# A change to a kernel

A Trainium2 kernel in raw Bass. Each change is traced through the code before it is run; then its result is given, and at the end why.

## The inputs

From the reference program:

~~~python
kernel_name = 'mk_gnn_preln_d4_gnn_r32_a43a1d'
~~~

The reference program's inputs, by name, type and shape:

~~~text
x: float32 [3125, 128]
src: int32 [53125]
dst: int32 [53125]
edge_type_50: int32 [53125]
L0_gnn_W_l: float32 [128, 128]
L0_gnn_b_l: float32 [128]
L0_gnn_W_r: float32 [128, 128]
L0_gnn_gamma: float32 [128]
L0_gnn_beta: float32 [128]
L1_gnn_W1: float32 [4, 128, 128]
L1_gnn_W2: float32 [4, 128, 128]
L1_gnn_Wroot: float32 [4, 128, 128]
L1_gnn_broot: float32 [4, 128]
L1_gnn_Wd: float32 [128, 4]
L2_gnn_Wl1: float32 [128, 128]
L2_gnn_bl1: float32 [128]
L2_gnn_Wr1: float32 [128, 128]
L2_gnn_Wl2: float32 [128, 128]
L2_gnn_bl2: float32 [128]
L2_gnn_Wr2: float32 [128, 128]
L2_gnn_bn_gamma: float32 [128]
L2_gnn_bn_beta: float32 [128]
L2_gnn_bn_mean: float32 [128]
L2_gnn_bn_var: float32 [128]
L3_gnn_bases: float32 [4, 128, 128]
L3_gnn_comps: float32 [50, 4]
L3_gnn_alpha: float32 [50, 1]
~~~

## The kernel

This version passes the check below. Parts that the changes do not touch are left out, as marked.

~~~python
import concourse.bass as bass
from concourse import mybir
from contextlib import ExitStack
F32 = mybir.dt.float32
BF16 = mybir.dt.bfloat16
F16 = mybir.dt.float16
I32 = mybir.dt.int32
ALU = mybir.AluOpType
ACT = mybir.ActivationFunctionType
AX = mybir.AxisListType
N = 3125
D = 128
E = 53125
B = 125
NB = N // B
TC = E // B
ET = 128
TILES = (E + NB * ET) // ET
REC = 6
SC = 17
# ... lines 21 to 23 left out
WC = TC // WCH
NREL = 50
NBAS = 4
BANK = 512
CH = [(c, min(BANK, N - c)) for c in range(0, N, BANK)]
AW = N + 1
XF = NB * D
BN_EPS = 1e-5
GS = 8
MID = 1562
def chainer(eng, s):
    n = [0]
    def link(ins):
        n[0] += 1
        ins.then_inc(s, 1)
        eng.wait_ge(s, n[0])
    return link
def build(nc, x, src, dst, etype, table, wmat, wcol, wrow, out):
    ctx = ExitStack()
    with ctx:
        def sb(name, shape, dt):
            return ctx.enter_context(nc.sbuf_tensor(name, shape, dt))
        def sem(name):
            return ctx.enter_context(nc.semaphore(name))
# ... lines 48 to 55 left out
        A = sb("A", [128, NB * AW], F16)
        R1 = sb("R1", [128, XF], F32)
        R2 = sb("R2", [128, XF], F32)
        P = sb("P", [128, 3 * XF], BF16)
        W = sb("W", [128, 12 * D], F32)
        ident = sb("ident", [128, 128], F32)
        iota = W[:, 0:128]
# ... lines 63 to 68 left out
        small = sb("small", [128, 160], F32)
        atb = sb("atb", [128, 3 * 500 + 126], F16)
        ones16 = sb("ones16", [128, 128], BF16)
        PS = ctx.enter_context(nc.psum_tensor("PS", [128, 8 * BANK], F32))
# ... lines 73 to 78 left out
        def carve(n):
            at[0] += n
            return AF[:, at[0] - n:at[0]]
# ... lines 82 to 103 left out
        with nc.Block() as block:
            @block.sync
            def _(sp):
                for k, a in enumerate((src, dst, etype)):
                    sp.dma_start(e_i[0:B, k * TC:(k + 1) * TC], a.rearrange("(p t) -> p t", t=TC)).then_inc(s_i, 16)
                sp.dma_start(tab[0:B, :], table[0:1, :].broadcast_to((B, NREL * 5))).then_inc(s_tab, 16)
                sp.dma_start(nodes(R1), rows(x)).then_inc(s_x0, 16)
                sp.wait_ge(s_fill, 3)
                sp.dma_start(d_list.rearrange("(p j) r -> p (j r)", p=ET), fills[:, :]).then_inc(s_filled, 16)
                sp.wait_ge(s_filled, 16)
            @block.gpsimd
            def _(pool):
                nc.gpsimd.iota(iota[:, :], [[1, 128]], base=0, channel_multiplier=0,
                               allow_small_or_imprecise_dtypes=True).then_inc(s_iota, 1)
                nc.gpsimd.iota(icol[:, :], [[0, 1]], base=0, channel_multiplier=1,
                               allow_small_or_imprecise_dtypes=True).then_inc(s_iota, 1)
                nc.gpsimd.memset(fills[:, :], 0.0).then_inc(s_fill, 1)
                pool.wait_ge(s_fill, 1)
                nc.gpsimd.memset(fills.rearrange("p (j r) -> p j r", r=REC)[:, :, 1:2], 200.0).then_inc(s_fill, 1)
                nc.gpsimd.memset(ones16[:, :], 1.0).then_inc(s_fill, 1)
            @block.vector
            def _(dve):
# ... lines 126 to 151 left out
                v.tensor_tensor(Hv, hif[f, :].unsqueeze(2).broadcast_to((B, TC, NB)),
                                iota[f, 0:NB].unsqueeze(1).broadcast_to((B, TC, NB)), ALU.is_equal).then_inc(s_H, 1)
# ... lines 154 to 173 left out
                for c in range(STEPS):
# ... lines 175 to 177 left out
                    ins = v.tensor_tensor(r, ps, incl[:, c * SC:(c + 1) * SC, :], ALU.add)
# ... lines 179 to 205 left out
            def _(act):
                TOTv = TOT[0:B, :].rearrange("p (b t) -> p t b", b=NB)
                for c in range(STEPS):
                    act.wait_ge(s_tot, c + 1)
                    ps = PS[0:B, (c % 4) * BANK:(c % 4) * BANK + SC * NB].rearrange("p (t b) -> p t b", b=NB)
                    nc.scalar.copy(TOTv[:, c * SC:(c + 1) * SC, :], ps).then_inc(s_tote, 1)
        s_w, s_ring, s_sa, s_sb2, s_step, s_v2, s_var, s_std, s_h0 = (
            sem(n) for n in ("weights_ready", "ring_ready", "scattered_a", "scattered_b", "scatter_step", "vec2", "var_ready", "std_ready", "h0_out"))
        s_acc = sem("weight_step")
        def layernorm(dve, link, s_var, s_std):
# ... lines 216 to 224 left out
            v.tensor_scalar(var, var, 1.0 / D, 1e-5, ALU.mult, ALU.add).then_inc(s_var, 1)
# ... lines 226 to 242 left out
        with nc.Block() as block:
            @block.vector
            def _(dve):
                v = nc.vector
                recv = rec[0:B, :].rearrange("p (t r) -> p t r", r=REC)
                for c in range(WCH):
                    tc = typf[0:B, c * WC:(c + 1) * WC]
                    with dve.Fori(0, NREL) as r:
                        base = 2 * NREL * c
                        v.tensor_scalar(mask[0:B, 0:WC], tc, iota[0:B, bass.ds(r, 1)], None, ALU.is_equal).then_inc(s_acc, 1)
                        dve.wait_ge(s_acc, r * 2 + (base + 1))
                        for b in range(NBAS):
                            w = recv[:, c * WC:(c + 1) * WC, 2 + b]
                            ins = v.scalar_tensor_tensor(w, mask[0:B, 0:WC], tab[0:B, bass.ds(r * NBAS + b, 1)], w, ALU.mult, ALU.add)
                        ins.then_inc(s_acc, 1)
                        dve.wait_ge(s_acc, r * 2 + (base + 2))
                    dve.sem_inc(s_w, 1)
                link = chainer(dve, s_v2)
# ... lines 261 to 263 left out
                dve.sem_inc(s_w, 1)
            @block.sync
            def _(sp):
                sp.wait_ge(s_w, WCH + 1)
                sp.dma_start(rows(d_h), nodes(R1)).then_inc(s_h0, 16)
                sp.wait_ge(s_h0, 16)
            @block.scalar
            def _(act):
                def fill_ring(i, first, half):
                    lo, hi = (0, SCA) if half == 0 else (SCA, SC)
                    if not first:
                        act.wait_ge((s_sa, s_sb2)[half], i * (16 * (hi - lo)))
                    nc.scalar.copy(posring[0:B, lo:hi], posi[0:B, bass.ds(i * SC + lo, hi - lo)])
                    nc.scalar.copy(recring[0:B, lo * REC:hi * REC],
                                   rec[0:B, bass.ds(i * (SC * REC) + lo * REC, (hi - lo) * REC)]).then_inc(s_ring, 1)
                per = STEPS // WCH
                for c in range(WCH):
# ... lines 281 to 283 left out
                        fill_ring(0, True, 1)
                    with act.Fori(max(c * per, 1), (c + 1) * per) as i:
                        fill_ring(i, False, 0)
                        fill_ring(i, False, 1)
                act_sqrt(act, s_var, s_std)
            @block.gpsimd
            def _(pool):
                with pool.Fori(0, STEPS) as i:
                    for k in range(SC):
                        if k in (0, SCA):
                            pool.wait_ge(s_ring, i * 2 + (1 if k == 0 else 2))
                            pool.sem_inc(s_step, 1)
                        pool.indirect_dma_start(
                            d_list[:, :], bass.IndirectOffsetOnAxis(ap=posring[0:B, k:k + 1], axis=0),
# ... lines 298 to 313 stand in the diff
                sp.dma_start(staged[:, :], d_list.rearrange("(p j) r -> p (j r)", p=ET)).then_inc(s_l, 16)
            @block.gpsimd
            def _(pool):
                nc.gpsimd.iota(inode[:, :], [[1, AW]], base=-MID, channel_multiplier=0,
                               allow_small_or_imprecise_dtypes=True).then_inc(s_cons, 1)
                nc.gpsimd.memset(zero16[:, :], 0.0).then_inc(s_cons, 1)
# ... lines 320 to 370 stand in the diff
            def _(pe):
                def row(b, first, last):
                    for c, w in CH:
                        mm = nc.tensor.matmul(PS[:, c:c + w], ones16[0:B, :], A[0:B, bass.ds(b * AW + c, w)], start=first, stop=last)
                    return mm
                row(0, True, False)
                with pe.Fori(1, NB - 1) as b:
                    row(b, False, False)
                row(NB - 1, False, True).then_inc(s_cd, 1)
            @block.vector
            def _(dve):
# ... lines 382 to 388 stand in the diff
                v.tensor_scalar(pos, cs, 0.0, None, ALU.is_gt).then_inc(s_c4, 1)
                dve.wait_ge(s_a4, 1)
                dve.wait_ge(s_c4, 1)
                link(v.reciprocal(dinv[0:B, :], dinv[0:B, :]))
                link(v.tensor_tensor(dinv[0:B, :], dinv[0:B, :], pos, ALU.mult))
                dve.wait_ge(s_cd, 1)
                for c, w in CH:
                    v.tensor_scalar(R1[0:1, c:c + w], PS[0:1, c:c + w], 1.0, None, ALU.max)
                    ins = v.tensor_scalar(R2[0:1, c:c + w], PS[0:1, c:c + w], 1.0, None, ALU.min)
                link(ins)
                v.reciprocal(R1[0:1, 0:N], R1[0:1, 0:N]).then_inc(s_c4, 1)
            @block.scalar
            def _(act):
                act.wait_ge(s_c4, 1)
                nc.scalar.activation(dinv[0:B, :], small[0:B, 0:NB], ACT.Sqrt).then_inc(s_a4, 1)
            @block.sync
            def _(sp):
                sp.wait_ge(s_c4, 2)
                sp.dma_start(d_invs.rearrange("b p -> p b"), small[0:B, NB:2 * NB],
                             allow_slow_non_contiguous=True).then_inc(s_st4, 16)
                sp.dma_start(d_invd, R1[0:1, 0:N]).then_inc(s_st4, 16)
                sp.dma_start(d_ind, R2[0:1, 0:N]).then_inc(s_st4, 16)
                sp.wait_ge(s_st4, 48)
# ... lines 412 to 414 left out
        def load_and_transpose(tag, h_src, w_src, nw):
            s_hin, s_win, s_t, s_te = (sem(f"{n}_{tag}") for n in ("h_in", "w_in", "hT_psum", "hT_sbuf"))
            with nc.Block() as block:
                @block.sync
                def _(sp):
                    if h_src is not None:
                        sp.dma_start(nodes(R1), rows(h_src)).then_inc(s_hin, 16)
                    if nw:
                        sp.dma_start(W[:, 0:nw], w_src).then_inc(s_win, 16)
                        sp.wait_ge(s_win, 16)
                @block.tensor
                def _(pe):
                    if h_src is not None:
                        pe.wait_ge(s_hin, 16)
                    for g, n in GROUPS:
                        for b in range(g, g + n):
                            t = nc.tensor.transpose(PS[:, g // GB * BANK + (b - g) * B:g // GB * BANK + (b - g + 1) * B],
                                                    nodes(R1)[:, b, :], ident[0:B, 0:B])
                        t.then_inc(s_t, 1)
                @block.scalar
                def _(act):
                    for k, (g, n) in enumerate(GROUPS):
                        act.wait_ge(s_t, k + 1)
                        nc.scalar.copy(R2[:, g * B:(g + n) * B], PS[:, k * BANK:k * BANK + n * B]).then_inc(s_te, 1)
                    act.wait_ge(s_te, len(GROUPS))
        def aggregate(tag):
            s_inv, s_m, s_me = (sem(f"{n}_{tag}") for n in ("inv_in", "sum_psum", "mean_ready"))
            with nc.Block() as block:
                @block.sync
                def _(sp):
                    sp.dma_start(R1[:, 0:N], d_invd.broadcast_to((128, N))).then_inc(s_inv, 16)
                @block.tensor
                def _(pe):
                    def row(b, first, last):
                        for p in range(3):
                            for c, w in CH:
                                mm = nc.tensor.matmul(PS[:, c:c + w], P[0:B, bass.ds(b * D + p * XF, D)],
# ... lines 452 to 459 left out
                def _(dve):
                    dve.wait_ge(s_inv, 16)
                    dve.wait_ge(s_m, 1)
                    for c, w in CH:
                        nc.vector.tensor_tensor(R1[:, c:c + w], PS[:, c:c + w], R1[:, c:c + w], ALU.mult).then_inc(s_me, 1)
                    dve.wait_ge(s_me, len(CH))
# ... lines 466 to 468 left out
        s_c0, s_p0, s_e0, s_v0, s_var0, s_std0, s_hn, s_t0, s_x1i, s_x1, s_x1o, s_ln1, s_lv1, s_ls1 = (
            sem(n) for n in ("cols_in", "lin_psum", "lin_sbuf", "vec5", "bn_var", "bn_std", "bn_done", "y0_psum", "x_again",
                             "x1_ready", "x1_out", "ln1_chain", "ln1_var", "ln1_std"))
        with nc.Block() as block:
            @block.sync
            def _(sp):
                sp.dma_start(cols[:, 0:8], wcol).then_inc(s_c0, 16)
                sp.wait_ge(s_p0, len(CH))
                sp.dma_start(nodes(R1), rows(x)).then_inc(s_x1i, 16)
                sp.wait_ge(s_x1, 1)
                sp.dma_start(rows(d_x), nodes(R1)).then_inc(s_x1o, 16)
            @block.tensor
            def _(pe):
                for c, w in CH:
                    nc.tensor.matmul(PS[:, c:c + w], W[:, 0:D], R1[:, c:c + w], start=True, stop=False)
                    nc.tensor.matmul(PS[:, c:c + w], W[:, D:2 * D], R2[:, c:c + w], start=False, stop=True).then_inc(s_p0, 1)
                pe.wait_ge(s_hn, 1)
                for g, n in GROUPS:
                    for b in range(g, g + n):
                        t = nc.tensor.transpose(PS[0:B, g // GB * BANK + (b - g) * D:g // GB * BANK + (b - g + 1) * D],
                                                PF[:, b * B:(b + 1) * B], ident[:, :])
                    t.then_inc(s_t0, 1)
            @block.scalar
            def _(act):
                act.wait_ge(s_c0, 16)
                for k, (c, w) in enumerate(CH):
                    act.wait_ge(s_p0, k + 1)
                    nc.scalar.activation(PF[:, c:c + w], PS[:, c:c + w], ACT.Identity, bias=cols[:, 0:1]).then_inc(s_e0, 1)
                act.wait_ge(s_var0, 1)
                nc.scalar.activation(cols[:, 9:10], cols[:, 9:10], ACT.Sqrt).then_inc(s_std0, 1)
                act_sqrt(act, s_lv1, s_ls1)
            @block.vector
            def _(dve):
                v = nc.vector
                link = chainer(dve, s_v0)
                dve.wait_ge(s_e0, len(CH))
# ... lines 505 to 510 left out
                v.tensor_scalar(cols[:, 9:10], cols[:, 9:10], 1.0 / N, BN_EPS, ALU.mult, ALU.add).then_inc(s_var0, 1)
# ... lines 512 to 517 left out
                dve.sem_inc(s_hn, 1)
# ... lines 519 to 523 left out
                dve.sem_inc(s_x1, 1)
# ... lines 525 to 535 left out
        s_id16 = sem("ident16_made")
        for q0, groups in SETS:
            s_at, s_ate, s_m2, s_i2, s_m2e, s_atu = (
                sem(f"{n}_{q0}") for n in ("at_psum", "at_sbuf", "sum2_psum", "inv2_in", "mean2", "at_used"))
            Q = len(groups)
            with nc.Block() as block:
                @block.tensor
                def _(pe):
# ... lines 544 to 549 left out
                    def products(db, q, first, last):
                        for k in range(3):
                            mm = nc.tensor.matmul(PS[:, q * BANK:q * BANK + groups[q][1] * B], P[0:B, bass.ds(db * D + k * XF, D)],
# ... lines 553 to 584 left out
                def _(dve):
                    if not q0:
                        nc.vector.tensor_copy(ident16, ident[:, :]).then_inc(s_id16, 1)
                    dve.wait_ge(s_atu, NB * Q)
                    if q0:
                        nc.vector.tensor_copy(PF[:, 0:3 * GB * B], hold).then_inc(s_m2e, 1)
                    for q, (g, n) in enumerate(groups):
                        d = hold[:, q * GB * B:q * GB * B + n * B] if not q0 else PF[:, g * B:(g + n) * B]
                        nc.vector.tensor_copy(d, PS[:, q * BANK:q * BANK + n * B]).then_inc(s_m2e, 1)
                    dve.wait_ge(s_m2e, len(groups) + (1 if q0 else 0))
        s_i2, s_w2, s_m3 = sem("inv_src_in"), sem("weights1_in"), sem("mean2_ready")
        inv2 = atb[:, 0:1600].bitcast(F32)
        with nc.Block() as block:
            @block.sync
            def _(sp):
                sp.dma_start(W[:, :], wmat[:, 2 * D:14 * D]).then_inc(s_w2, 16)
                for k, (c, w) in enumerate(MCH):
                    if k:
                        sp.wait_ge(s_m3, k)
                    sp.dma_start(inv2[:, 0:w], d_invs_row[:, c:c + w].broadcast_to((128, w))).then_inc(s_i2, 16)
                sp.wait_ge(s_w2, 16)
            @block.vector
            def _(dve):
                for k, (c, w) in enumerate(MCH):
                    dve.wait_ge(s_i2, 16 * (k + 1))
                    nc.vector.tensor_tensor(PF[:, c:c + w], PF[:, c:c + w], inv2[:, 0:w], ALU.mult).then_inc(s_m3, 1)
                dve.wait_ge(s_m3, len(MCH))
# ... lines 612 to 617 left out
        s_b1, s_lg, s_cx, s_ce, s_z, s_zr, s_xi, s_zs, s_xo, s_v6, s_zf = (
            sem(n) for n in ("bias1_in", "logits_psum", "logits_ready", "coef_exp", "z_psum", "z_ready", "xb_in", "z_scaled",
                             "xb_out", "vec6", "coef_ready"))
        s_xs, s_xd = sem("xb_sum"), sem("z_add")
        with nc.Block() as block:
            @block.sync
            def _(sp):
                sp.dma_start(brb, wrow[0:1, 0:512].broadcast_to((B, 512))).then_inc(s_b1, 16)
                sp.dma_start(wd[:, :], wmat[:, 20 * D:20 * D + NBAS]).then_inc(s_b1, 16)
                def body(b, first):
                    if not first:
                        sp.wait_ge(s_xs, b)
                        sp.dma_start(rows(d_x)[:, bass.ds(b - 1, 1), :], xb[0:B, 0:D].unsqueeze(1)).then_inc(s_xo, 16)
                        sp.wait_ge(s_xo, b * 16)
                    sp.dma_start(xb[0:B, 0:D].unsqueeze(1), rows(d_x)[:, bass.ds(b, 1), :]).then_inc(s_xi, 16)
# ... lines 633 to 639 left out
            def _(pe):
                pe.wait_ge(s_b1, 32)
                for b in range(NB):
                    mm = nc.tensor.matmul(PS[0:B, 7 * BANK + b * NBAS:7 * BANK + (b + 1) * NBAS], R2[:, b * B:(b + 1) * B], wd[:, :],
                                          start=True, stop=True)
                mm.then_inc(s_lg, 1)
                pe.sem_inc(s_zf, 2)
                for b in range(NB):
                    pe.wait_ge(s_zf, b + 1)
                    for m, t in enumerate((R2, R1, PF)):
                        mm = nc.tensor.matmul(PS[0:B, b % 2 * BANK:(b % 2 + 1) * BANK], t[:, b * B:(b + 1) * B],
                                              W[:, m * 512:(m + 1) * 512], start=m == 0, stop=m == 2)
                    mm.then_inc(s_z, 1)
            @block.vector
            def _(dve):
# ... lines 655 to 662 left out
                v.tensor_tensor(lg, lg, bc, ALU.subtract).then_inc(s_cx, 1)
# ... lines 664 to 667 left out
                dve.sem_inc(s_cx, 1)
                dve.wait_ge(s_b1, 32)
                acc = small[0:B, NB:NB + D]
                def one(b, k):
                    dve.wait_ge(s_z, b + 1)
                    v.tensor_tensor(zb, PS[0:B, k * BANK:(k + 1) * BANK], brb, ALU.add).then_inc(s_zr, 1)
                    dve.wait_ge(s_zs, b + 1)
                    v.tensor_reduce(acc, zb.rearrange("p (k d) -> p d k", k=NBAS), AX.X, ALU.add).then_inc(s_xd, 1)
# ... lines 676 to 683 left out
            def _(act):
# ... lines 685 to 687 left out
                with act.Fori(0, NB) as b:
                    act.wait_ge(s_zr, b + 1)
                    act.sem_inc(s_zf, 1)
                    for k in range(NBAS):
                        ins = nc.scalar.activation(zb[:, k * D:(k + 1) * D], zb[:, k * D:(k + 1) * D], ACT.Relu,
                                                   scale=coef[0:B, bass.ds(b * NBAS + k, 1)])
                    ins.then_inc(s_zs, 1)
        def norm_layer(tag):
            s_x, s_c, s_lv, s_ls = (sem(f"{n}_{tag}") for n in ("x_in", "chain", "ln_var", "ln_std"))
            with nc.Block() as block:
                @block.sync
                def _(sp):
                    sp.dma_start(nodes(R1), rows(d_x)).then_inc(s_x, 16)
                @block.vector
                def _(dve):
                    dve.wait_ge(s_x, 16)
                    link = chainer(dve, s_c)
                    layernorm(dve, link, s_lv, s_ls)
                    split(link)
                @block.scalar
                def _(act):
                    act_sqrt(act, s_lv, s_ls)
# ... lines 710 to 712 left out
        s_c7, s_v7, s_s7, s_p7, s_h2, s_x7, s_n7, s_r7, s_o7 = (
            sem(n) for n in ("l2_in", "vec7", "bn2_std", "y2_psum", "h2_ready", "x2_in", "norm2", "norm_root", "x3_out"))
        with nc.Block() as block:
            @block.sync
            def _(sp):
                sp.dma_start(PF[:, 0:N], d_ind.broadcast_to((128, N))).then_inc(s_c7, 16)
                sp.dma_start(PF[0:B, F0:F0 + D], wrow[0:1, 512:640].broadcast_to((B, D))).then_inc(s_c7, 16)
                sp.wait_ge(s_p7, 1)
                sp.dma_start(nodes(R1), rows(d_x)).then_inc(s_x7, 16)
                sp.wait_ge(s_n7, 2)
                sp.dma_start(rows(d_x), nodes(R1)).then_inc(s_o7, 16)
                sp.wait_ge(s_o7, 16)
            @block.vector
            def _(dve):
# ... lines 727 to 735 left out
                link(v.tensor_scalar(R2[:, 0:N], R2[:, 0:N], sc, sh, ALU.mult, ALU.add))
                dve.wait_ge(s_c7, 32)
                link(v.tensor_scalar(PF[:, 0:N], PF[:, 0:N], sh, None, ALU.mult))
                link(v.scalar_tensor_tensor(R1[:, 0:N], R1[:, 0:N], sc, PF[:, 0:N], ALU.mult, ALU.add))
                dve.sem_inc(s_h2, 1)
# ... lines 741 to 743 left out
                for k, (g, n) in enumerate(GROUPS):
                    link(v.tensor_tensor(y[:, g:g + n, :], PS[0:B, k * BANK:k * BANK + n * D].rearrange("p (b d) -> p b d", b=n),
                                         blb.unsqueeze(1).broadcast_to((B, n, D)), ALU.add))
                link(v.tensor_tensor(nodes(R2), y, y, ALU.mult))
                nrm = small[0:B, 0:NB]
                v.tensor_reduce(nrm, nodes(R2), AX.X, ALU.add).then_inc(s_n7, 1)
# ... lines 750 to 752 left out
                link(v.tensor_tensor(y, y, nrm.unsqueeze(2).broadcast_to((B, NB, D)), ALU.mult))
                dve.wait_ge(s_x7, 16)
                link(v.tensor_tensor(nodes(R1), nodes(R1), y, ALU.add))
                dve.sem_inc(s_n7, 1)
            @block.scalar
            def _(act):
                act.wait_ge(s_h2, 1)
                nc.scalar.activation(cols[:, 10:11], cols[:, 10:11], ACT.Sqrt).then_inc(s_s7, 1)
                act.wait_ge(s_n7, 1)
                nc.scalar.activation(small[0:B, 0:NB], small[0:B, 0:NB], ACT.Sqrt).then_inc(s_r7, 1)
            @block.tensor
            def _(pe):
                pe.wait_ge(s_h2, 2)
                for b in range(NB):
                    o = PS[0:B, b // GB * BANK + b % GB * D:b // GB * BANK + (b % GB + 1) * D]
                    nc.tensor.matmul(o, R1[:, b * B:(b + 1) * B], W[:, 0:D], start=True, stop=False)
                    mm = nc.tensor.matmul(o, R2[:, b * B:(b + 1) * B], W[:, D:2 * D], start=False, stop=True)
                mm.then_inc(s_p7, 1)
        at[0] = 0
        lst = carve(TILES * REC)
        xs = carve(XF)
        G = carve(GS * D)
# ... lines 775 to 780 stand in the diff
        jfirst = carve(TILES)
        tile_f = carve(TILES)
        tile_at = carve(TILES).bitcast(I32)
        jcmp = carve(TILES * NB)
        startf = carve(NB)
        WB = carve(NBAS * D)
        s_l8, s_x8, s_v8, s_lv8, s_ls8, s_h8, s_h8o, s_w8, s_j8 = (
            sem(n) for n in ("list_again", "x3_in", "vec8", "ln3_var", "ln3_std", "h3_ready", "h3_out", "bases_in", "tile_iota"))
        with nc.Block() as block:
            @block.sync
            def _(sp):
                sp.dma_start(nodes(R1), rows(d_x)).then_inc(s_x8, 16)
                sp.dma_start(xs[0:B, :].rearrange("p (b d) -> p b d", b=NB), rows(d_x)).then_inc(s_x8, 16)
                sp.dma_start(lst[:, :], d_list.rearrange("(p j) r -> p (j r)", p=ET)).then_inc(s_l8, 16)
                sp.dma_start(WB[:, :], wmat[:, 16 * D:20 * D]).then_inc(s_w8, 16)
                sp.wait_ge(s_h8, 1)
                sp.dma_start(rows(d_h), nodes(R1)).then_inc(s_h8o, 16)
                sp.wait_ge(s_h8o, 16)
                sp.wait_ge(s_l8, 16)
                sp.wait_ge(s_w8, 16)
            @block.vector
            def _(dve):
                link = chainer(dve, s_v8)
                v = nc.vector
                dve.wait_ge(s_j8, 2)
                z = slice(0, 1)
                cmp3 = jcmp[z, :].rearrange("p (j b) -> p j b", b=NB)
                jb = jrow[z, :].unsqueeze(2).broadcast_to((1, TILES, NB))
                link(v.tensor_copy(startf[z, :], starts[z, 0:NB]))
                sbv = startf[z, :].unsqueeze(1).broadcast_to((1, TILES, NB))
                link(v.tensor_tensor(cmp3, jb, sbv, ALU.is_equal))
                link(v.tensor_reduce(jfirst[z, :], cmp3, AX.X, ALU.add))
                link(v.tensor_tensor(cmp3, jb, sbv, ALU.is_ge))
                link(v.tensor_reduce(tile_f[z, :], cmp3, AX.X, ALU.add))
# ... lines 815 to 818 left out
                link(v.tensor_scalar(jrow[z, :], jrow[z, :], -5.0, None, ALU.add))
                link(v.tensor_tensor(jrow[z, :], jrow[z, :], jfirst[z, :], ALU.mult))
                link(v.tensor_scalar(jrow[z, :], jrow[z, :], 5.0, 32.0, ALU.add, ALU.mult))
                link(v.tensor_tensor(jrow[z, :], jrow[z, :], tile_f[z, :], ALU.add))
                link(v.tensor_copy(tile_at[z, :], jrow[z, :]))
                dve.wait_ge(s_x8, 32)
                layernorm(dve, link, s_lv8, s_ls8)
                link(nc.vector.tensor_tensor(nodes(R1), nodes(R1), dinv[0:B, :].unsqueeze(2).broadcast_to((B, NB, D)), ALU.mult))
                dve.sem_inc(s_h8, 1)
            @block.scalar
            def _(act):
                act_sqrt(act, s_lv8, s_ls8)
            @block.gpsimd
            def _(pool):
                nc.gpsimd.iota(iota, [[1, 128]], base=0, channel_multiplier=0,
# ... lines 834 to 841 stand in the diff
        OS = 4
        with nc.Block() as block:
            @block.gpsimd
            def _(pool):
                with pool.Fori(0, TILES // GS) as i:
                    for k in range(GS):
                        if k % 4 == 0:
                            pool.wait_ge(s_ix[k // 4], i * 16 + 16)
                            pool.sem_inc(s_st8, 1)
                        pool.wait_ge(s_gf, i * GS + (k + 1))
                        pool.sem_inc(s_st8, 1)
                        pool.indirect_dma_start(G[:, k * D:(k + 1) * D], None, d_h[:, :],
                                                bass.IndirectOffsetOnAxis(ap=ixr[:, k:k + 1], axis=0)).then_inc(s_g[k], 16)
            @block.sync
            def _(sp):
                sp.wait_ge(s_idx, 1)
                def body(i, first):
                    for q in range(2):
                        if not first:
                            for k in range(4 * q, 4 * q + 4):
                                sp.wait_ge(s_g[k], i * 16)
                        sp.dma_start(ixr[:, 4 * q:4 * q + 4], idx_i[:, bass.ds(i * GS + 4 * q, 4)]).then_inc(s_ix[q], 16)
                body(0, True)
                with sp.Fori(1, TILES // GS) as i:
                    body(i, False)
                sp.wait_ge(s_ye8, len(GROUPS))
                sp.dma_start(rows(out), xs[0:B, :].rearrange("p (b d) -> p b d", b=NB)).then_inc(s_o8, 16)
                sp.wait_ge(s_o8, 16)
# ... lines 870 to 876 stand in the diff
            @block.vector
            def _(dve):
                v = nc.vector
                v.tensor_copy(idx_i[:, :], lst.rearrange("p (j r) -> p j r", r=REC)[:, :, 0]).then_inc(s_idx, 1)
# ... lines 881 to 887 stand in the diff
                        ins.then_inc(s_oh8, 1)
                for k, (g, n) in enumerate(GROUPS):
                    dve.wait_ge(s_y8, k + 1)
                    for b in range(g, g + n):
                        o = xs[0:B, b * D:(b + 1) * D]
                        ins = v.scalar_tensor_tensor(o, PS[0:B, k * BANK + (b - g) * D:k * BANK + (b - g + 1) * D],
                                                     dinv[0:B, b:b + 1], o, ALU.mult, ALU.add)
                    ins.then_inc(s_ye8, 1)
            @block.tensor
            def _(pe):
                pe.sem_inc(s_gf, GS)
                pe.sem_inc(s_tev, 4)
                with pe.Fori(0, TILES // GS) as i:
                    for k in range(GS):
                        where = pe.value_load(tile_at[0:1, bass.ds(i * GS + k, 1)], min_val=0, max_val=5 * 32 + NB - 1)
# ... lines 903 to 909 stand in the diff
                                         skip_group_check=True).then_inc(s_gf, 1)
                pe.wait_ge(s_tev, NB + 4)
                for k, (g, n) in enumerate(GROUPS):
                    for b in range(g, g + n):
                        for m in range(NBAS):
                            mm = nc.tensor.matmul(PS[0:B, k * BANK + (b - g) * D:k * BANK + (b - g + 1) * D],
                                                  T[:, b * LHW + m * B:b * LHW + (m + 1) * B], WB[:, m * D:(m + 1) * D],
                                                  start=m == 0, stop=m == NBAS - 1)
                    mm.then_inc(s_y8, 1)
def kernel(x, src, dst, edge_type_50, L0_gnn_W_l, L0_gnn_b_l, L0_gnn_W_r, L0_gnn_gamma, L0_gnn_beta, L1_gnn_W1, L1_gnn_W2,
           L1_gnn_Wroot, L1_gnn_broot, L1_gnn_Wd, L2_gnn_Wl1, L2_gnn_bl1, L2_gnn_Wr1, L2_gnn_Wl2, L2_gnn_bl2, L2_gnn_Wr2,
           L2_gnn_bn_gamma, L2_gnn_bn_beta, L2_gnn_bn_mean, L2_gnn_bn_var, L3_gnn_bases, L3_gnn_comps, L3_gnn_alpha):
    import numpy as _np
    import concourse.bacc as _bacc
# ... lines 924 to 939 left out
    o = nc.dram_tensor("out_x", (N, D), F32, kind="ExternalOutput").ap()
# ... lines 941 to 943 left out
~~~

## The check

Each version is built for the chip and then run in the instruction-level simulator with its race detector on. The run must end, and the outputs must be finite and agree with the reference within bounds. A version can fail by a data race, a semaphore race, a deadlock, NaN or inf, wrong values, a read of memory that it has not written, or a refusal by the build. The simulator fills memory that was never written with NaN and refuses most reads of bytes that still belong to an earlier tile.

## Change 1, to the kernel above

~~~diff
--- before.py
+++ after.py
@@ -298,16 +298,25 @@
                             recring[0:B, k * REC:(k + 1) * REC], None).then_inc(s_sa if k < SCA else s_sb2, 16)
                 pool.wait_ge(s_sa, 16 * SCA * STEPS)
                 pool.wait_ge(s_sb2, 16 * (SC - SCA) * STEPS)
+        WIN = 2 * BANK
         OH = R2[:, :].bitcast(F16)
         OHW = XF
         inode = R1[:, 0:AW // 2].bitcast(F16)
         dstl = R1[:, 1600:1600 + TILES]
         lol = R1[:, 2100:2100 + TILES]
+        dloc = R1[:, 2540:2540 + TILES]
+        csum = R1[:, 2990:2990 + 2 * NB]
         loh = atb
-        csum = R1[:, 2600:2600 + NB * len(CH)]
+        atw = atb[:, 0:1600].bitcast(F32)
+        win = atw[:, 300:300 + TILES].bitcast(I32)
+        winb = OH[0:1, 0:TILES]
+        bad = R2[:, 1000:1000 + TILES]
+        scr = R2[:, 1500:1500 + TILES]
+        badsum = R2[:, 2000:2002]
         zero16 = sb("zero16", [128, 2], BF16)
-        s_l, s_cons, s_list, s_oh, s_ohf, s_blk, s_ev, s_acte = (
-            sem(n) for n in ("list_in", "node_iota", "list_split", "onehots_ready", "onehots_free", "block_done", "block_evacuated", "act3"))
+        wide = small[0:1, 158:159].bitcast(I32)
+        s_l, s_cons, s_v3, s_wb, s_wp, s_bs, s_bp = (
+            sem(n) for n in ("list_in", "node_iota", "vec3", "window_row", "window_psum", "outside_sums", "outside_psum"))
         with nc.Block() as block:
             @block.sync
             def _(sp):
@@ -320,51 +329,101 @@
             @block.vector
             def _(dve):
                 v = nc.vector
+                link = chainer(dve, s_v3)
                 dve.wait_ge(s_l, 16)
                 dve.wait_ge(s_cons, 2)
                 sv = staged.rearrange("p (j r) -> p j r", r=REC)
-                v.tensor_scalar(dstl, sv[:, :, 0], -float(MID), None, ALU.add).then_inc(s_list, 1)
-                v.tensor_copy(lol, sv[:, :, 1]).then_inc(s_list, 1)
-                dve.wait_ge(s_list, 2)
-                with dve.Fori(0, TILES // 2) as i:
-                    for k in range(2):
-                        dve.wait_ge(s_ohf, i * 2 + (k + 1))
-                        v.tensor_scalar(OH[:, k * OHW:k * OHW + AW], inode[:, :], dstl[:, bass.ds(i * 2 + k, 1)], None, ALU.is_equal)
-                        v.tensor_scalar(loh[:, k * 128:k * 128 + 128], iota[:, :], lol[:, bass.ds(i * 2 + k, 1)], None,
-                                        ALU.is_equal).then_inc(s_oh, 1)
+                link(v.tensor_copy(win[0:1, :], sv[0:1, :, 0]))
+                link(v.tensor_scalar(win[0:1, :], win[0:1, :], 9, None, ALU.logical_shift_right))
+                link(v.tensor_copy(scr[0:1, :], win[0:1, :]))
+                link(v.tensor_scalar(scr[0:1, :], scr[0:1, :], float(len(CH) - 2), float(BANK), ALU.min, ALU.mult))
+                link(v.tensor_copy(win[0:1, :], scr[0:1, :]))
+                v.tensor_copy(winb.bitcast(BF16), scr[0:1, :]).then_inc(s_wb, 1)
+                link(v.tensor_scalar(dstl, sv[:, :, 0], -float(MID), None, ALU.add))
+                link(v.tensor_copy(lol, sv[:, :, 1]))
+                dve.wait_ge(s_wp, 1)
+                link(v.tensor_tensor(dloc, dstl, PS[:, 0:TILES], ALU.subtract))
+                link(v.tensor_scalar(bad, dloc, float(WIN - MID), None, ALU.is_ge))
+                link(v.scalar_tensor_tensor(bad, dloc, -float(MID), bad, ALU.is_lt, ALU.add))
+                link(v.scalar_tensor_tensor(bad, lol, float(B), bad, ALU.is_lt, ALU.mult))
+                link(v.tensor_reduce(badsum[:, 0:1], bad, AX.X, ALU.add))
+                v.tensor_copy(badsum[:, 1:2].bitcast(BF16)[:, 0:1], badsum[:, 0:1]).then_inc(s_bs, 1)
+                dve.wait_ge(s_bp, 1)
+                link(v.tensor_scalar(scr[0:1, 0:1], PS[0:1, BANK:BANK + 1], 1.0, None, ALU.min))
+                link(v.tensor_copy(wide, scr[0:1, 0:1]))
             @block.tensor
             def _(pe):
-                pe.wait_ge(s_cons, 2)
-                pe.sem_inc(s_ohf, 2)
-                with pe.Fori(0, NB) as b:
-                    first = pe.value_load(starts[0:1, bass.ds(b, 1)], min_val=0, max_val=TILES - 1)
-                    end = pe.value_load(starts[0:1, bass.ds(b + 1, 1)], min_val=1, max_val=TILES)
-                    pe.wait_ge(s_ev, b + 1)
-                    for c, w in CH:
-                        nc.tensor.matmul(PS[:, c:c + 2], ones16[:, :], zero16[:, 0:2], start=True, stop=False,
-                                         skip_group_check=True)
-                    with pe.Fori(first, end) as j:
-                        pe.wait_ge(s_oh, j + 1)
-                        slot = j % 2
+                pe.wait_ge(s_wb, 1)
+                nc.tensor.matmul(PS[:, 0:TILES], ones16[0:1, :], winb.bitcast(BF16), start=True, stop=True).then_inc(s_wp, 1)
+                pe.wait_ge(s_bs, 1)
+                nc.tensor.matmul(PS[0:1, BANK:BANK + 2], badsum[:, 1:2].bitcast(BF16)[:, 0:1], ones16[:, 0:2], start=True,
+                                 stop=True).then_inc(s_bp, 1)
+        EV = 4 * BANK
+        s_oh, s_ohf, s_blk, s_eva, s_evd = (
+            sem(n) for n in ("onehots_ready", "onehots_free", "block_done", "block_left_by_act", "block_left_by_dve"))
+        with nc.Block() as block:
+            @block.vector
+            def _(dve):
+                v = nc.vector
+                def tiles(slots, pitch, width, target):
+                    with dve.Fori(0, NB) as b:
+                        first = dve.value_load(starts[0:1, bass.ds(b, 1)], min_val=0, max_val=TILES - 1)
+                        end = dve.value_load(starts[0:1, bass.ds(b + 1, 1)], min_val=1, max_val=TILES)
+                        with dve.Fori(first, end) as j:
+                            dve.wait_ge(s_ohf, j + (5 - slots))
+                            v.tensor_scalar(OH[:, bass.ds(j % slots * pitch, width)], inode[:, 0:width], target[:, bass.ds(j, 1)],
+                                            None, ALU.is_equal)
+                            v.tensor_scalar(loh[:, bass.ds(j % slots * 128, 128)], iota[:, :], lol[:, bass.ds(j, 1)], None,
+                                            ALU.is_equal).then_inc(s_oh, 1)
+                        dve.wait_ge(s_blk, b + 1)
+                        v.tensor_scalar(A[0:B, bass.ds(b * AW + EV, N - EV)], PS[0:B, EV:N], 0.0, None, ALU.add, ALU.add,
+                                        accum_out=csum[0:B, bass.ds(b * 2 + 1, 1)]).then_inc(s_evd, 1)
+                over = dve.value_load(wide, min_val=0, max_val=1)
+                with dve.If(over == 0):
+                    tiles(4, WIN, WIN, dloc)
+                with dve.Else():
+                    tiles(2, OHW, AW, dstl)
+            @block.tensor
+            def _(pe):
+                pe.sem_inc(s_ohf, 4)
+                def tiles(slots, pitch, banks_of):
+                    with pe.Fori(0, NB) as b:
+                        first = pe.value_load(starts[0:1, bass.ds(b, 1)], min_val=0, max_val=TILES - 1)
+                        end = pe.value_load(starts[0:1, bass.ds(b + 1, 1)], min_val=1, max_val=TILES)
+                        pe.wait_ge(s_eva, b + 1)
+                        pe.wait_ge(s_evd, b + 1)
                         for c, w in CH:
-                            mm = nc.tensor.matmul(PS[:, c:c + w], loh[:, bass.ds(slot * 128, 128)],
-                                                  OH[:, bass.ds(slot * OHW + c, w)], start=False, stop=False,
+                            nc.tensor.matmul(PS[:, c:c + w], ones16[:, :], zero16[:, 0:1].broadcast_to((128, w)), start=True,
+                                             stop=False, skip_group_check=True)
+                        with pe.Fori(first, end) as j:
+                            banks = banks_of(j)
+                            pe.wait_ge(s_oh, j + 1)
+                            for at_, o, w in banks:
+                                mm = nc.tensor.matmul(PS[:, at_ if isinstance(at_, slice) else bass.ds(at_, w)],
+                                                      loh[:, bass.ds(j % slots * 128, 128)],
+                                                      OH[:, bass.ds(j % slots * pitch + o, w)], start=False, stop=False,
+                                                      skip_group_check=True)
+                            mm.then_inc(s_ohf, 1)
+                        for c, w in CH:
+                            mm = nc.tensor.matmul(PS[:, c:c + 2], ones16[:, :], zero16[:, 0:2], start=False, stop=True,
                                                   skip_group_check=True)
-                        mm.then_inc(s_ohf, 1)
-                    for c, w in CH:
-                        mm = nc.tensor.matmul(PS[:, c:c + 2], ones16[:, :], zero16[:, 0:2], start=False, stop=True,
-                                              skip_group_check=True)
-                    mm.then_inc(s_blk, 1)
+                        mm.then_inc(s_blk, 1)
+                def window(j):
+                    at_ = pe.value_load(win[0:1, bass.ds(j, 1)], min_val=0, max_val=BANK * (len(CH) - 2))
+                    return [(at_ + k * BANK, k * BANK, BANK) for k in range(2)]
+                over = pe.value_load(wide, min_val=0, max_val=1)
+                with pe.If(over == 0):
+                    tiles(4, WIN, window)
+                with pe.Else():
+                    tiles(2, OHW, lambda j: [(slice(c, c + w), c, w) for c, w in CH])
             @block.scalar
             def _(act):
-                act.wait_ge(s_list, 2)
-                act.sem_inc(s_ev, 1)
+                act.sem_inc(s_eva, 1)
+                act.sem_inc(s_evd, 1)
                 with act.Fori(0, NB) as b:
                     act.wait_ge(s_blk, b + 1)
-                    for k, (c, w) in enumerate(CH):
-                        ins = nc.scalar.activation(A[0:B, bass.ds(b * AW + c, w)], PS[0:B, c:c + w], ACT.Copy,
-                                                   accum_out=csum[0:B, bass.ds(b * len(CH) + k, 1)])
-                    ins.then_inc(s_ev, 1)
+                    nc.scalar.activation(A[0:B, bass.ds(b * AW, EV)], PS[0:B, 0:EV], ACT.Copy,
+                                         accum_out=csum[0:B, bass.ds(b * 2, 1)]).then_inc(s_eva, 1)
         s_cd, s_v4, s_st4, s_c4, s_a4 = (sem(n) for n in ("deg_psum", "vec4", "degs_out", "deg_ready", "deg_sqrt"))
         with nc.Block() as block:
             @block.tensor
@@ -382,7 +441,7 @@
                 v = nc.vector
                 link = chainer(dve, s_v4)
                 cs = cnt_src[0:B, :]
-                link(v.tensor_reduce(cs, csum[0:B, :].rearrange("p (b k) -> p b k", b=NB), AX.X, ALU.add))
+                link(v.tensor_reduce(cs, csum[0:B, :].rearrange("p (b k) -> p b k", k=2), AX.X, ALU.add))
                 ms, inv, pos = (small[0:B, k * NB:(k + 1) * NB] for k in range(3))
                 link(v.tensor_scalar(ms, cs, 1.0, None, ALU.max))
                 link(v.reciprocal(inv, ms))
@@ -775,6 +834,7 @@
         ixr = carve(GS).bitcast(I32)
         LHW = NBAS * B
         LH = carve(4 * LHW)
+        OHP = carve(4 * B)
         T = carve(NB * LHW)
         idx_i = carve(TILES).bitcast(I32)
         jrow = carve(TILES)
@@ -834,8 +894,8 @@
                                allow_small_or_imprecise_dtypes=True).then_inc(s_j8, 1)
                 nc.gpsimd.iota(jrow[0:1, :], [[1, TILES]], base=0, channel_multiplier=0,
                                allow_small_or_imprecise_dtypes=True).then_inc(s_j8, 1)
-        s_gf, s_oh8, s_tev, s_y8, s_ye8, s_o8, s_st8, s_idx = (
-            sem(n) for n in ("rows_used", "weighted_onehots", "t_sbuf", "y_psum", "y_added",
+        s_lh8, s_gf, s_oh8, s_tev, s_y8, s_ye8, s_o8, s_st8, s_idx = (
+            sem(n) for n in ("onehots_complete", "rows_used", "weighted_onehots", "t_sbuf", "y_psum", "y_added",
                              "out_stored", "gather_step", "indices_int"))
         s_g = [sem(f"gathered_{k}") for k in range(GS)]
         s_ix = [sem(f"index_ring_{q}") for q in range(2)]
@@ -870,7 +930,14 @@
             @block.scalar
             def _(act):
                 with act.Fori(0, NB) as b:
+                    first = act.value_load(starts[0:1, bass.ds(b, 1)], min_val=0, max_val=TILES - 1)
                     end = act.value_load(starts[0:1, bass.ds(b + 1, 1)], min_val=1, max_val=TILES)
+                    with act.Fori(first, end) as j:
+                        act.wait_ge(s_oh8, j + 1)
+                        for k in (2, 3):
+                            ins = nc.scalar.activation(LH[:, bass.ds(j % OS * LHW + k * B, B)], OHP[:, bass.ds(j % OS * B, B)], ACT.Copy,
+                                                       scale=lst[:, bass.ds(j * REC + (2 + k), 1)])
+                        ins.then_inc(s_lh8, 1)
                     act.wait_ge(s_gf, end + GS)
                     nc.scalar.copy(T[:, bass.ds(b * LHW, LHW)], PS[:, bass.ds(b % 4 * BANK, LHW)]).then_inc(s_tev, 1)
                 act.wait_ge(s_tev, NB + 4)
@@ -881,7 +948,9 @@
                 with dve.Fori(0, TILES // OS) as i:
                     for q in range(OS):
                         dve.wait_ge(s_gf, i * OS + (q + GS - OS + 1))
-                        for k in range(NBAS):
+                        v.tensor_scalar(OHP[:, q * B:(q + 1) * B], iota[:, 0:B], lst[:, bass.ds(i * (OS * REC) + (q * REC + 1), 1)], None,
+                                        ALU.is_equal)
+                        for k in range(2):
                             ins = v.tensor_scalar(LH[:, q * LHW + k * B:q * LHW + (k + 1) * B], iota[:, 0:B],
                                                   lst[:, bass.ds(i * (OS * REC) + (q * REC + 1), 1)],
                                                   lst[:, bass.ds(i * (OS * REC) + (q * REC + 2 + k), 1)], ALU.is_equal, ALU.mult)
@@ -903,7 +972,7 @@
                         pe.wait_ge(s_tev, where % 32 + 1)
                         nc.tensor.matmul(PS[:, bass.ds(where // 32 * BANK, 2)], ones16[:, :], zero16[:, 0:2], start=True, stop=True,
                                          skip_group_check=True)
-                        pe.wait_ge(s_oh8, i * GS + (k + 1))
+                        pe.wait_ge(s_lh8, i * GS + (k + 1))
                         pe.wait_ge(s_g[k], i * 16 + 16)
                         nc.tensor.matmul(PS[:, bass.ds(where % 4 * BANK, LHW)], G[:, k * D:(k + 1) * D],
                                          LH[:, k % OS * LHW:(k % OS + 1) * LHW], start=False, stop=True,
~~~

### Trace

1. The diff in order.
- Hunk 1: new views in R1 (`dloc`, moved `csum`), in atb (`atw`, `win`), in R2 (`winb`, `bad`, `scr`, `badsum`), and `wide` in small. The semaphore list is new.
- Hunk 2: the list block computes windows on DVE with two PE matmuls. A new block builds one-hots, accumulates into banks 0-6, and evacuates through ACT and DVE.
- Hunk 3: the `csum` reduction takes k=2.
- Hunk 4: `OHP = carve(4 * B)`.
- Hunks 5-8: `s_lh8`; ACT makes products 2 and 3 of LH; DVE makes OHP and products 0 and 1; PE waits on `s_lh8`.

2. Layout. TILES = 56325 // 128 = 440, XF = 3200, AW = 3126, and CH has 7 chunks, the last 3072:3125. In R1, inode takes words 0:1563, dstl 1600:2040, lol 2100:2540, dloc 2540:2980, csum 2990:3040, all disjoint. In atb, four loh slots take 512 F16, which is words 0:256, and win takes words 300:740 of 800. In R2, winb takes words 0:220, bad 1000:1440, scr 1500:1940, badsum 2000:2002. OH slots take 4*1024 F16, words 0:2048, and overlay these only in the next block. The wide path ends at F16 3200+3126 = 6326 of 6400. All fits.

3. Window arithmetic. dst of partition 0 becomes int32, is shifted right by 9, then `min 5.0, mult 512.0` gives 0..2560, exact in bf16. Every dependent step goes through `link`. PE waits `s_wb` 1; K=1 ones times winb puts the window in every partition of PS[:, 0:440]. DVE waits `s_wp` before reading. dloc = dst-1562-win, and inode[0:1024] holds col-1562, so a match means col = dst-win. Edge: dst 3124, win 2560 gives column 564, landing at PS 3124. Correct.

4. Can an edge outside the window be lost? `bad` is dloc >= -538 or dloc < -1562, times lol < 125. Padding has lo 200 and does not count. The row sum goes to bf16 (nonnegative, so it cannot cancel), PE sums it with M=1 in bank 1, and `min 1.0` gives wide 0 or 1. A nonzero count selects the full-width branch, so any dst order is handled. Columns 158:159 of small lie beyond the printed uses (up to 153); the left-out definitions are not assumed.

5. Who still needs staged when scr and win are written? The old ACT held its A writes behind `s_list` 2, which fits staged lying in A; its definition is left out. A is now written only in the following block.

6. One-hot ring. PE posts `sem_inc(s_ohf, 4)`. With 4 slots DVE waits j+1: j=0 passes, j=4 needs one finished tile, j=100 needs 97, tiles 0..96, freeing slot 0. With 2 slots it waits j+3: j=2 needs 5 = 4+1. Both are right. PE waits `s_oh` j+1, and DVE posts one per j from first to end, contiguous over blocks, so the counts agree.

7. Is `s_evd` a semaphore race, with ACT and DVE both adding? At b=0 PE needs 1. DVE's first increment comes after `s_blk` 1, which PE produces after passing `s_evd` 1, which only ACT's increment can meet. At b=1 it needs 2, ACT's one plus DVE's. The increments are causally ordered. `s_eva` has one poster.

8. PSUM access. ACT reads 0:2048 (banks 0-3); DVE reads 2048:3125 (banks 4-6). The Trainium skill's PSUM page makes two engines in one bank and quadrant an error; here the banks differ, and PE re-enters only after both semaphores. `s_blk` is on the last matmul, and the skill's tensor page says matmuls complete in program order. Four banks in one ACT read is 2048 elements, within the 4K limit stated for ScalarE.

9. Untouched banks: in a windowed block some banks receive no one-hot. The opening matmul now spans w columns with a zero-stride zero16, so all columns 0:3125 hold zero with bits set. Window bank 6 is written to column 3584; columns 3125 and above have clear bits, are overwritten, and are never read. No NaN enters.

10. csum. ACT writes 2b and DVE 2b+1 for b=0..24, all 50 words, each before the reduction. The last accumulates have no later wait within their block, and the old ACT's last `s_ev` was also unawaited with A and csum read by other engines next, so the block end orders them. DVE's accumulator output is fp32; its A output is f16 holding small counts. `ALU.add` with 0.0 leaves values unchanged.

11. Space for OHP. In fp32 words: 2640+3200+1024+8+2000+500+12500+5*440+11000+25+512 = 35609, against 25*3126/2 = 39075. It fits with 3466 words left.

12. Layer 8 coverage: PE loops over all 440 tiles, waiting `s_lh8` up to 440, yet ACT posts only for first..end, up to starts[25]. If starts[25] were the true tile count, perhaps near 428, PE would hang. The old first stage settles it: DVE's last wait was `s_ohf` >= 440, and `s_ohf` was 2 plus the tiles consumed over the same starts, so starts[25] was at least 438. A count of real tiles would not reach this reliably; an end set to TILES does. The setting line is left out, but a passing run demands this range. The list is unchanged, so coverage is 440 with that end.

13. Layer 8 ring. DVE at tile t waits `s_gf` t+5, with 8 preposted, so t-3 tiles are done and slot t%4 is free. OHP slot t%4 was read by ACT for tile t-4 before `s_lh8` t-3, which PE waited on before that matmul, so the DVE overwrite is ordered. ACT's columns 2 and 3 of LH are written after `s_oh8` t+1, which follows DVE's `s_gf` wait. ACT's scale column is j*6+4 or j*6+5, the same as the old q*6+2+k. PE gets products 0 and 1 through ACT's wait on DVE.

14. Does ACT's interleaving deadlock? After block b's products ACT waits `s_gf` end+8, met by PE finishing tiles below end. From ACT those need only products already made and evacuations of earlier blocks. Then ACT goes on to b+1 while PE waits for `s_lh8`. No cycle. Its PSUM copy still targets bank b%4, while PE works in another.

15. Operands: PE, DVE and ACT loads come from SBUF; no GpSimd touches PSUM; the shift is int32 in and out; Copy takes a [128,1] scale, allowed as ScalarE's per-partition scale. The raw builder's If/Else and scalar forms remain the unknown.

16. Forecast: the riskiest change is PE's wait on `s_lh8` for all 440 tiles; the old `s_ohf` count bounds starts[25] and closes it to the forced end. Reuse of OHP closes through `s_lh8` then `s_gf`. No fault is met, so a pass is expected.

Verdict before the run: it passes the check (chance of passing: 83 in 100).

### Result

The version passed the check.

## Why change 1 passed

A near version failed with a data race:

~~~text
PsumBankConflict: PSUM bank conflict (core 0): DVE READ(PS) and the earlier Activation READ(PS) both use PSUM bank 3, partitions 0-31, and nothing orders them: the earlier instruction is Activation instruction #127 and engine DVE is only synchronized with Activation instructions through #126.
Prior Instruction I-1658 : ACT Activation out=[dt.float16@A_set:R[Activation_tmp_1648][[78150, 125], [1, 1560]], dt.float32@R1_set:R[Activation_tmp_1656][[3200, 125], [1, 1]]] in=[dt.float32@PS_set:[[4096, 125], [1, 1560]], 0, 1, 0] func=ActivationFunctionType.Copy  update:S[block_left_by_act]++1
[cut]
~~~

From that version to this one:

~~~diff
--- before.py
+++ after.py
@@ -359,5 +359,5 @@
                 nc.tensor.matmul(PS[0:1, BANK:BANK + 2], badsum[:, 1:2].bitcast(BF16)[:, 0:1], ones16[:, 0:2], start=True,
                                  stop=True).then_inc(s_bp, 1)
-        EV = 3 * BANK + 24
+        EV = 4 * BANK
         s_oh, s_ohf, s_blk, s_eva, s_evd = (
             sem(n) for n in ("onehots_ready", "onehots_free", "block_done", "block_left_by_act", "block_left_by_dve"))
~~~

The easiest place to break was the shared evacuation of each finished block. Both engines start on the same event: ACT runs `act.wait_ge(s_blk, b + 1)` and DVE runs `dve.wait_ge(s_blk, b + 1)`, and nothing orders one read against the other. Only the split column keeps them apart. With `EV = 4 * BANK` = 2048, ACT reads columns 0:2048 (banks 0 to 3) and DVE reads 2048:3125 (banks 4 to 6).

The near version had `EV = 3 * BANK + 24` = 1560. ACT's `[1, 1560]` read then ran 24 columns into bank 3 (1536:1560), and DVE's began at 1560 in the same bank. The columns were disjoint but the bank was shared. The message names exactly this pair: DVE READ(PS) and Activation READ(PS) in bank 3, with "nothing orders them".

The deciding rule comes from the message and from the Trainium skill's PSUM page: two engines may not access one bank and quadrant at once, two reads included.

PE is kept out by `pe.wait_ge(s_eva, b + 1)` and `pe.wait_ge(s_evd, b + 1)` before it reopens the banks.

On a chip. No chip run of this version is shown, and a pass in the simulator leaves that open.

The trace in hindsight. The forecast was right. Step 8 decided it, with banks 0-3 against 4-6 and PE held by both semaphores. Step 16 ranked the `s_lh8` count as riskiest, while the near run failed at the split of step 8. Steps 5, 11, 12 and 15 leaned on left-out lines or the builder: where `staged` lies, the size of `AF`, the value set in `starts`, the If/Else forms. The passing run settles, for the simulator and its inputs, that the build accepts the forms and that the 440 waits on `s_lh8` are met. It does not show which branch of `wide` ran.

To carry over. When a PSUM evacuation is split between two engines released by the same semaphore, check that the split column is a whole multiple of the 512-column fp32 bank; disjoint columns are not enough, even for two reads.
